# A change to a kernel

A Trainium2 kernel in raw Bass. Each change is traced through the code before it is run; then its result is given, and at the end why.

## The inputs

From the reference program:

~~~python
kernel_name = 'mk_adj_preln_d2_adj_r2_6ce142'
_drawn_inputs = setup_inputs
def setup_inputs(seed: int=0):
    np.random.seed(seed)
    _w = jnp.asarray
    def _rec_inputs():
        import jax
        import jax.numpy as jnp
        _gk = jax.random.key(seed)
        x = -0.0002928 + 1 * jax.random.normal(jax.random.fold_in(_gk, 1), (4096, 256), jnp.float32)
        _w = (1.0 + jnp.arange(4096, dtype=jnp.float32)) ** (-0.5)
        _w = _w / _w.mean()
        _pij = jnp.clip(0.000488281 * _w[:, None] * _w[None, :], 0.0, 1.0)
        _a = jax.random.uniform(jax.random.fold_in(_gk, 2), (4096, 4096)) < _pij
        _af = _a.astype(jnp.float32)
        adj = _af
        return (x, adj)
    x, adj = _rec_inputs()
    def _L0_gnn_setup():
        import jax, jax.numpy as jnp
        import numpy as np
        N = 4096
        D_IN = 256
        HEADS = 8
        DPH = 256 // HEADS
        EDGE_P = 0.01
        key = jax.random.key(seed)
        k1, k2, k3 = jax.random.split(key, 3)
        H = jax.random.normal(k1, (N, D_IN), dtype=jnp.float32)
        adj = (jax.random.uniform(k2, (N, N)) < EDGE_P).astype(jnp.float32)
        limit = float(np.sqrt(6.0 / (D_IN + DPH)))
        W = jax.random.uniform(k3, (HEADS, D_IN, DPH), jnp.float32, -limit, limit)
        b = jnp.zeros((HEADS, DPH), jnp.float32)
        return {'H': H, 'adj': adj, 'W': W, 'b': b}
    _L0_gnn_all = _L0_gnn_setup()
    _L0_gnn_in = {k: v for k, v in _L0_gnn_all.items() if k in ('W', 'b')}
    del _L0_gnn_all
    def _L1_gnn_setup():
        import jax, jax.numpy as jnp
        import numpy as np
        N = 4096
        DIN = 256
        DOUT = 256
        key = jax.random.key(seed)
        k1, k2, k3 = jax.random.split(key, 3)
        H_in = jax.random.normal(k1, (N, DIN), dtype=jnp.float32)
        u = jax.random.uniform(k2, (N, N), dtype=jnp.float32)
        upper = (u < 0.005).astype(jnp.float32)
        upper = jnp.triu(upper, k=1)
        A = upper + upper.T
        limit = np.sqrt(6.0 / (DIN + DOUT)).astype(np.float32)
        W = jax.random.uniform(k3, (DIN, DOUT), dtype=jnp.float32, minval=-limit, maxval=limit)
        return {'H_in': H_in, 'A': A, 'W': W}
    _L1_gnn_all = _L1_gnn_setup()
    _L1_gnn_in = {k: v for k, v in _L1_gnn_all.items() if k in ('W',)}
    del _L1_gnn_all
    return {'x': x, 'adj': adj, 'L0_gnn_W': _L0_gnn_in['W'], 'L0_gnn_b': _L0_gnn_in['b'], 'L1_gnn_W': _L1_gnn_in['W']}
def setup_inputs(seed=0):
    import zlib
    import numpy as np
    out = dict(_drawn_inputs(seed))
    spreads = {'L0_gnn_b': (0.0, 0.1)}
    factors = {}
    for name, (base, spread) in spreads.items():
        noise = np.random.default_rng([zlib.crc32(name.encode()), seed]).standard_normal(out[name].shape)
        drawn = base * np.exp(spread * noise) if base else spread * noise
        out[name] = jnp.asarray(drawn.astype(out[name].dtype))
    for name, factor in factors.items():
        out[name] = (out[name] * factor).astype(out[name].dtype)
    return out
~~~

## The kernel

This version passes the check below. Lines that stand in the diff are not repeated here, as marked.

~~~python
from contextlib import ExitStack
import concourse.bass as bass
from concourse import mybir
from concourse.alu_op_type import AluOpType as ALU
DT = mybir.dt
ACT = mybir.ActivationFunctionType
P = 128
N = 4096
D = 256
BLOCKS = N // P
CHUNK = 512
CHUNKS = N // CHUNK
BATCH = CHUNK // P
GROUP_BLOCKS = 2
GROUP = GROUP_BLOCKS * CHUNK
GROUPS = BLOCKS // GROUP_BLOCKS
STAGES = 4
RING = 8
KEPT_FIRST, KEPT_LAST = 1, CHUNKS - 2
KEPT = KEPT_LAST - KEPT_FIRST + 1
ALL0 = CHUNKS * GROUPS
CHECKS0 = KEPT * GROUPS
H_SCALE = 2.0 ** 11
A_UNIT = 2.0 ** -14
S_UNSCALE = 1.0 / (H_SCALE * A_UNIT)
# ... lines 26 to 36 stand in the diff
        self.engine, self.sem, self.base, self.count = engine, sem, 0, 0
    def step(self, instruction):
        instruction.then_inc(self.sem, 1)
        self.count += 1
    def settle(self):
        self.engine.wait_ge(self.sem, self.base + self.count)
    def link(self, instruction):
        self.step(instruction)
        self.settle()
def build(nc, x_in, adj_in, w0_in, w1_in, b_in, out):
    with ExitStack() as ctx:
        def sb(name, shape, dt):
            return ctx.enter_context(nc.sbuf_tensor(name, shape, dt))
        def sem(name):
            return ctx.enter_context(nc.semaphore(name))
        kept = sb("kept", [P, KEPT * GROUPS * GROUP], DT.float8e5)
        ring = sb("ring", [P, RING * GROUP], DT.float8e5)
        stage = sb("stage", [P, STAGES, GROUP], DT.float32)
        hsplit = sb("hsplit", [P, BLOCKS, 2, D], DT.float16)
        xs = sb("xs", [P, BLOCKS, D], DT.float32)
        w = sb("w", [P, 2, D], DT.float32)
        st = sb("st", [P, 2, CHUNK], DT.float32)
        bias = sb("bias", [P, D], DT.float32)
# ... lines 60 to 67 stand in the diff
        bn = sb("bn", [P, BATCH, 6], DT.float32)
        mean_twice = sb("mean_twice", [P, 2, BATCH], DT.float32)
        mean_diff = sb("mean_diff", [P, BATCH], DT.float32)
        m2_sum = sb("m2_sum", [P, BATCH], DT.float32)
        radicand = sb("radicand", [P, 2, CHUNKS, 2 * BATCH], DT.float32)
        root = sb("root", [P, 2, CHUNKS, 2 * BATCH], DT.float32)
        inv = sb("inv", [P, 2, CHUNKS, 2 * BATCH], DT.float32)
        newton = sb("newton", [P, 2 * BATCH], DT.float32)
# ... lines 76 to 83 stand in the diff
        ring16 = ring[:].bitcast(DT.uint16)
        ring32 = ring[:].bitcast(DT.uint32)
        eye32 = eye8[:].bitcast(DT.uint32)
        x_loaded = [sem(f"x_loaded{b}") for b in range(CHUNKS)]
        staged = [sem(f"staged{s}") for s in range(STAGES)]
        w_loaded = sem("w_loaded")
        bias_loaded = sem("bias_loaded")
        cast_done = sem("cast_done")
        check_done = sem("check_done")
        deg_added = sem("deg_added")
        edge_sums = sem("edge_sums")
        pe_groups = sem("pe_groups")
        s_evacuated = sem("s_evacuated")
        w_product = sem("w_product")
        w_read = sem("w_read")
        degrees_read = sem("degrees_read")
        radicand_ready = sem("radicand_ready")
        root_ready = sem("root_ready")
        norm_ready = sem("norm_ready")
        h_ready = sem("h_ready")
        split_ready = sem("split_ready")
        biased = sem("biased")
        consts = sem("consts")
        diag_added = sem("diag_added")
        out_ready = sem("out_ready")
        stored = sem("stored")
        dve_step = sem("dve_step")
        block = ctx.enter_context(nc.Block())
        def tile8(c, g):
            if KEPT_FIRST <= c <= KEPT_LAST:
                o = ((c - KEPT_FIRST) * GROUPS + g) * GROUP
                return kept[:, o:o + GROUP]
            s = g % RING
# ... lines 117 to 124 stand in the diff
                    sp.nop(nofuse=True)
                    sp.wait_ge(check_done, checks)
                src = adj_in[c, :, g * GROUP:(g + 1) * GROUP] if isinstance(c, int) else \
                    adj_in[bass.ds(c, 1), :, g * GROUP:(g + 1) * GROUP].rearrange("a p f -> (a p) f")
                sp.dma_start(stage[:, s, :], src).then_inc(staged[s], 16)
            def load_x(b):
# ... lines 131 to 204 stand in the diff
            act.activation(eye8[:], eye[:], ACT.Copy, scale=A_UNIT, saturate=False).then_inc(diag_added, 1)
            def cast(layer, c, g):
                n = load_index(layer, c, g)
                act.wait_ge(staged[n % STAGES], 16 * (n // STAGES + 1))
                if not KEPT_FIRST <= c <= KEPT_LAST:
                    u = ring_use(layer, c, g) - RING
# ... lines 211 to 218 stand in the diff
                k = 4 if layer == 0 else 8
                act.wait_ge(radicand_ready, layer * CHUNKS + b + 1)
                nc.scalar.activation(root[:, layer, b, 0:k], radicand[:, layer, b, 0:k], ACT.Sqrt
                                     ).then_inc(root_ready, 1)
            def normalise(layer, b):
                act.wait_ge(norm_ready, layer * CHUNKS + b + 1)
                if layer * CHUNKS + b >= 2:
                    act.wait_ge(split_ready, layer * CHUNKS + b - 1)
                for j in range(BATCH):
                    m = b * BATCH + j
                    last = nc.scalar.activation(hfull[:, b % 2, j, :], xs[:, m, :], ACT.Relu,
                                                bias=norm_bias[:, layer, m:m + 1], scale=norm_scale[:, layer, m:m + 1])
# ... lines 231 to 250 stand in the diff
                        evacuate(0, c - 1)
                    if g == 13:
                        square_roots(1, c - 1)
            for g in range(GROUPS):
                cast(0, CHUNKS - 1, g)
                if g == 7:
                    evacuate(0, CHUNKS - 2)
                if g == 9:
# ... lines 259 to 272 stand in the diff
            for c in range(CHUNKS - 1):
                evacuate(1, c)
            for g in range(RING, GROUPS):
                cast(1, CHUNKS - 1, g)
            evacuate(1, CHUNKS - 1)
        @block.vector
        def _(dve):
            chain = Chain(dve, dve_step)
            def statistics(layer, b):
                turn = b % 2 if layer == 0 else 0
                if layer == 0 and b > 0:
                    dve.wait_ge(radicand_ready, b)
                if layer == 0 and b > 1:
                    dve.wait_ge(norm_ready, b - 1)
                for j in range(BATCH):
                    chain.step(nc.vector.bn_stats(bn[:, j, :], block_of(xs, b * BATCH + j)))
                mean_even, m2_even, mean_odd, m2_odd = (bn[:, :, i] for i in (1, 2, 4, 5))
                chain.settle()
                chain.step(nc.vector.tensor_tensor(mean_twice[:, turn], mean_even, mean_odd, ALU.add))
                chain.step(nc.vector.tensor_tensor(mean_diff[:], mean_even, mean_odd, ALU.subtract))
                chain.step(nc.vector.tensor_tensor(m2_sum[:], m2_even, m2_odd, ALU.add))
                chain.settle()
                chain.step(nc.vector.scalar_tensor_tensor(out=mean_diff[:], in0=mean_diff[:], scalar=0.25,
                                                          in1=mean_diff[:], op0=ALU.mult, op1=ALU.mult))
                chain.step(nc.vector.tensor_scalar(m2_sum[:], m2_sum[:], 1.0 / D, EPS, ALU.mult, ALU.add))
                chain.settle()
                nc.vector.tensor_tensor(part_of(radicand, layer, b, 0, BATCH), m2_sum[:], mean_diff[:], ALU.add
                                        ).then_inc(radicand_ready, 1)
            def block_of(t, m):
                return t[:, m, :] if isinstance(m, int) else t[:, bass.ds(m, 1), :].rearrange("p a d -> p (a d)")
            def part_of(t, layer, b, lo, hi):
                v = t[:, layer]
                return v[:, b, lo:hi] if isinstance(b, int) else \
                    v[:, bass.ds(b, 1), lo:hi].rearrange("p a d -> p (a d)")
# ... lines 307 to 331 stand in the diff
                    dve.wait_ge(pe_groups, (CHUNKS - 1) * GROUPS + 2 * b + 2)
# ... lines 333 to 340 stand in the diff
                column = bad[:, index:index + 1] if isinstance(index, int) else bad[:, bass.ds(index, 1)]
# ... lines 342 to 349 stand in the diff
                elif KEPT_FIRST <= c <= KEPT_LAST:
# ... lines 351 to 423 stand in the diff
                    epilogue0(CHUNKS - 2)
                if g == 9:
# ... lines 426 to 442 stand in the diff
            epilogue1(0)
            with dve.Fori(1, CHUNKS - 2) as c:
                epilogue1(c)
            for g in range(8, 12):
                check1(CHUNKS - 1, g)
            epilogue1(CHUNKS - 2)
            for g in range(12, GROUPS):
                check1(CHUNKS - 1, g)
            epilogue1(CHUNKS - 1)
        @block.gpsimd
        def _(pool):
            pool.memset(eye[:], 0.0).then_inc(consts, 1)
            pool.wait_ge(consts, 1)
            pool.affine_select(out=eye[:], in_=eye[:], compare_op=ALU.not_equal, fill=1.0, base=0,
                               pattern=[[-1, P]], channel_multiplier=1).then_inc(consts, 1)
            pool.memset(per_edge[:], 1.0 / BYTE_UNIT).then_inc(consts, 1)
            pool.wait_ge(bias_loaded, 16)
            for b in range(CHUNKS):
                rows = xs[:, b * BATCH:(b + 1) * BATCH, :]
                pool.wait_ge(h_ready, b + 1)
                pool.tensor_tensor(rows, rows, bias[:].unsqueeze(1).to_broadcast([P, BATCH, D]), ALU.add
                                   ).then_inc(biased, 1)
            diagonals = BATCH
            step = (CHUNK + P) // 4
            def add_eye(words, base):
                for j in range(diagonals):
                    o = base + j * step
                    d = words[:, o:o + P // 4] if isinstance(o, int) else words[:, bass.ds(o, P // 4)]
                    last = nc.gpsimd.tensor_tensor(d, d, eye32, ALU.add)
                last.then_inc(diag_added, 1)
            pool.wait_ge(diag_added, 1)
            pool.wait_ge(cast_done, ALL0 + 2)
            add_eye(ring32, 0)
            with pool.Fori(KEPT_FIRST, KEPT_LAST + 1) as c:
                tile_words = GROUP // 4
                add_eye(kept32, (c - KEPT_FIRST) * (GROUPS * tile_words) + c * (2 * tile_words))
            for b in range(CHUNKS - 1):
                pool.wait_ge(out_ready, b + 1)
                pool.dma_start(out[:, b * BATCH * D:(b + 1) * BATCH * D],
                               xs[:, b * BATCH:(b + 1) * BATCH, :].rearrange("p j d -> p (j d)")).then_inc(stored, 16)
            pool.wait_ge(cast_done, ALL0 + 2 * GROUPS)
            add_eye(ring32, (GROUPS - 2) % RING * (GROUP // 4))
            b = CHUNKS - 1
            pool.wait_ge(out_ready, b + 1)
            pool.dma_start(out[:, b * BATCH * D:(b + 1) * BATCH * D],
                           xs[:, b * BATCH:(b + 1) * BATCH, :].rearrange("p j d -> p (j d)")).then_inc(stored, 16)
            pool.wait_ge(stored, 16 * CHUNKS)
def kernel(x, adj, L0_gnn_W, L0_gnn_b, L1_gnn_W):
    import numpy as np
    import concourse.bacc as bacc
    from concourse.bass_utils import run_bass_kernel_spmd
    x, adj, w0, b0, w1 = (np.asarray(a) for a in (x, adj, L0_gnn_W, L0_gnn_b, L1_gnn_W))
    arrays = {
        "x_in": np.ascontiguousarray(x.reshape(BLOCKS, P, D).transpose(1, 0, 2)).reshape(P, BLOCKS * D),
        "adj_in": np.ascontiguousarray(adj.reshape(CHUNKS, CHUNK, BLOCKS, P).transpose(0, 3, 2, 1)
                                       ).reshape(CHUNKS, P, BLOCKS * CHUNK),
        "w0_in": np.ascontiguousarray(w0.transpose(1, 0, 2)).reshape(D, D),
        "w1_in": np.ascontiguousarray(w1),
        "b_in": np.ascontiguousarray(b0).reshape(D),
    }
    nc = bacc.Bacc("TRN2", target_bir_lowering=False, num_devices=1)
    ins = [nc.dram_tensor(k, v.shape, DT.float32, kind="ExternalInput").ap() for k, v in arrays.items()]
    out = nc.dram_tensor("out", (P, BLOCKS * D), DT.float32, kind="ExternalOutput").ap()
    build(nc, *ins, out)
    r = run_bass_kernel_spmd(nc, [arrays], core_ids=[0])
    return np.ascontiguousarray(r.results[0]["out"].reshape(P, BLOCKS, D).transpose(1, 0, 2)).reshape(N, D)
~~~

## The check

Each version is built for the chip and then run in the instruction-level simulator with its race detector on. The run must end, and the outputs must be finite and agree with the reference within bounds. A version can fail by a data race, a semaphore race, a deadlock, NaN or inf, wrong values, a read of memory that it has not written, or a refusal by the build. The simulator fills memory that was never written with NaN and refuses most reads of bytes that still belong to an earlier tile.

## Change 1, to the kernel above

~~~diff
--- before.py
+++ after.py
@@ -26,11 +26,13 @@
 EPS = 1e-5
 BYTE_UNIT = 4.0
 STEPS0 = (BATCH + 5) + 6 + 1
+def position(c, g):
+    return 2 * g + c if isinstance(c, int) and c < 2 else c * GROUPS + g
 def ring_use(layer, c, g):
     return (2 * layer + (c != 0)) * GROUPS + g
 def load_index(layer, c, g):
     if layer == 0:
-        return c * GROUPS + g
+        return position(c, g)
     return ALL0 + (c != 0) * GROUPS + g
 class Chain:
     def __init__(self, engine, sem):
@@ -60,8 +62,8 @@
         hfull = sb("hfull", [P, 2, BATCH, D], DT.float32)
         bad_out = sb("bad_out", [P, GROUP], DT.uint8)
         bad = sb("bad", [P, ALL0], DT.float32)
-        byte_sum = sb("byte_sum", [P, GROUP // 2], DT.uint16)
-        edge_sum = sb("edge_sum", [P, CHUNK], DT.bfloat16)
+        byte_sum = sb("byte_sum", [P, 2, GROUP // 2], DT.uint16)
+        edge_sum = sb("edge_sum", [P, 2, CHUNK], DT.bfloat16)
         per_edge = sb("per_edge", [P, 1], DT.bfloat16)
         eye = sb("eye", [P, P], DT.float32)
         eye8 = sb("eye8", [P, P], DT.float8e5)
@@ -76,8 +78,8 @@
         norm_scale = sb("norm_scale", [P, 2, BLOCKS], DT.float32)
         norm_bias = sb("norm_bias", [P, 2, BLOCKS], DT.float32)
         ps_s = [[ctx.enter_context(nc.psum_tensor(f"ps_s{a}{q}", [P, CHUNK], DT.float32)) for q in range(2)]
-                for a in range(2)]
-        ps_w = [ctx.enter_context(nc.psum_tensor(f"ps_w{j}", [P, CHUNK], DT.float32)) for j in range(BATCH)]
+                for a in range(3)]
+        ps_w = [ctx.enter_context(nc.psum_tensor(f"ps_w{j}", [P, CHUNK], DT.float32)) for j in range(2)]
         ps_deg = ps_w[0][:, D:D + BATCH]
         kept16 = kept[:].bitcast(DT.uint16)
         kept32 = kept[:].bitcast(DT.uint32)
@@ -117,8 +119,8 @@
             return ring[:, s * GROUP:(s + 1) * GROUP]
         @block.sync
         def _(sp):
-            def load(c, g, casts, checks=None):
-                s = g % STAGES
+            def load(c, g, n, casts, checks=None):
+                s = n % STAGES
                 if casts is not None:
                     sp.wait_ge(cast_done, casts)
                 if checks is not None:
@@ -131,74 +133,98 @@
                 sp.dma_start(xs[:, b * BATCH:(b + 1) * BATCH, :],
                              x_in[:, b * BATCH * D:(b + 1) * BATCH * D].rearrange("p (j d) -> p j d", d=D)
                              ).then_inc(x_loaded[b], 16)
+            def load_w(w_in):
+                sp.dma_start(w[:], w_in.rearrange("(q p) e -> p q e", p=P)).then_inc(w_loaded, 16)
+            def free_of(n):
+                before = n - STAGES
+                return (None, None) if before < 0 else (before + 1, before // 2 + 1 if before % 2 else None)
             load_x(0)
+            for n in range(2 * GROUPS):
+                load(n % 2, n // 2, n, *free_of(n))
+                if n % 4 == 1 and n // 4 + 1 < CHUNKS:
+                    load_x(n // 4 + 1)
+                if n == 3:
+                    sp.dma_start(bias[:], b_in.partition_broadcast(P)).then_inc(bias_loaded, 16)
+                if n == 15:
+                    load_w(w0_in)
             for g in range(GROUPS):
-                load(0, g, g - STAGES + 1 if g >= STAGES else None)
-                if g % 2 == 0 and g // 2 + 1 < CHUNKS:
-                    load_x(g // 2 + 1)
-                if g == 1:
-                    sp.dma_start(bias[:], b_in.partition_broadcast(P)).then_inc(bias_loaded, 16)
-                if g == 7:
-                    sp.dma_start(w[:], w0_in.rearrange("(q p) e -> p q e", p=P)).then_inc(w_loaded, 16)
+                n = 2 * GROUPS + g
+                load(2, g, n, *(free_of(n) if g < STAGES else (n - STAGES + 1, GROUPS + g - STAGES + 1)))
+            with sp.Fori(3, KEPT_LAST + 1) as c:
+                for g in range(GROUPS):
+                    load(c, g, g, c * GROUPS + (g - STAGES + 1), (c - 1) * GROUPS + (g - STAGES + 1))
             for g in range(GROUPS):
-                load(1, g, GROUPS + g - STAGES + 1, g - STAGES + 1 if g >= STAGES else None)
-            with sp.Fori(2, KEPT_LAST + 1) as c:
+                n = load_index(0, CHUNKS - 1, g)
+                load(CHUNKS - 1, g, n, n - STAGES + 1, min(CHECKS0, CHECKS0 + g - STAGES + 1))
+            for c in (0, CHUNKS - 1):
                 for g in range(GROUPS):
-                    load(c, g, c * GROUPS + (g - STAGES + 1), (c - 1) * GROUPS + (g - STAGES + 1))
-            for g in range(GROUPS):
-                load(CHUNKS - 1, g, (CHUNKS - 1) * GROUPS + g - STAGES + 1, min(CHECKS0, CHECKS0 + g - STAGES + 1))
-            for i, c in enumerate((0, CHUNKS - 1)):
-                for g in range(GROUPS):
-                    load(c, g, ALL0 + i * GROUPS + g - STAGES + 1, max(CHECKS0, CHECKS0 + i * GROUPS + g - STAGES + 1))
-                    if c == 0 and g == 8:
+                    n = load_index(1, c, g)
+                    load(c, g, n, n - STAGES + 1, max(CHECKS0, CHECKS0 + n - ALL0 - STAGES + 1))
+                    if c == 0 and g == 4:
                         sp.wait_ge(w_product, CHUNKS * BATCH)
-                        sp.dma_start(w[:], w1_in.rearrange("(q p) e -> p q e", p=P)).then_inc(w_loaded, 16)
+                        load_w(w1_in)
         @block.tensor
         def _(pe):
             def w_products(layer, c):
                 pe.wait_ge(s_evacuated, layer * (2 * CHUNKS) + 2 * (c + 1))
                 pe.wait_ge(w_loaded, layer * 16 + 16)
+                def degrees():
+                    pe.wait_ge(edge_sums, c + 1)
+                    for i in range(BATCH):
+                        nc.tensor.matmul(ps_deg[:, i:i + 1], edge_sum[:, c % 2, i * P:(i + 1) * P], per_edge[:],
+                                         start=True, stop=True)
                 for j in range(BATCH):
-                    if c > 0:
-                        pe.wait_ge(w_read, layer * (CHUNKS * BATCH) + ((c - 1) * BATCH + j + 1))
-                    if j == 0 and c > 0:
-                        pe.wait_ge(degrees_read, c)
-                    if j == 0:
+                    if j >= 2 or c > 0:
+                        pe.wait_ge(w_read, layer * (CHUNKS * BATCH) + (c * BATCH + j - 1))
+                    if j == 2:
+                        pe.wait_ge(degrees_read, c + 1)
+                    if j == 0 and isinstance(layer, int):
+                        if layer == 0:
+                            degrees()
+                    elif j == 0:
                         with pe.If(layer == 0):
-                            pe.wait_ge(edge_sums, c + 1)
-                            for i in range(BATCH):
-                                nc.tensor.matmul(ps_deg[:, i:i + 1], edge_sum[:, i * P:(i + 1) * P], per_edge[:],
-                                                 start=True, stop=True)
+                            degrees()
                     for q in range(2):
-                        last = nc.tensor.matmul(ps_w[j][:, 0:D], st[:, q, j * P:(j + 1) * P], w[:, q, :],
+                        last = nc.tensor.matmul(ps_w[j % 2][:, 0:D], st[:, q, j * P:(j + 1) * P], w[:, q, :],
                                                 start=q == 0, stop=q == 1)
                     last.then_inc(w_product, 1)
-            if True:
-                pe.wait_ge(consts, 3)
-                with pe.Fori(0, 2) as layer:
-                    for c in range(CHUNKS):
-                        for g in range(GROUPS):
-                            if c == 0 and g % 2 == 0:
-                                pe.wait_ge(split_ready, layer * CHUNKS + (g // 2 + 1))
-                            if g // 2 == c:
-                                pe.wait_ge(diag_added, layer * (c + 1) + 1)
-                            pe.wait_ge(cast_done, c * GROUPS + g + 1)
-                            if not KEPT_FIRST <= c <= KEPT_LAST:
-                                again = ALL0 - (c != 0) * KEPT * GROUPS
-                                pe.wait_ge(cast_done, layer * again + (c * GROUPS + g + 1))
-                            pe.nop(nofuse=True)
-                            for i in range(GROUP_BLOCKS):
-                                m = g * GROUP_BLOCKS + i
-                                for q in range(2):
-                                    for part in range(2):
-                                        last = nc.tensor.matmul(
-                                            ps_s[c % 2][q][:], hsplit[:, m, part, q * P:(q + 1) * P],
-                                            tile8(c, g)[:, i * CHUNK:(i + 1) * CHUNK],
-                                            start=m == 0 and part == 0, stop=m == BLOCKS - 1 and part == 1)
-                            last.then_inc(pe_groups, 1)
-                            if c > 0 and g == 1:
-                                w_products(layer, c - 1)
-                    w_products(layer, CHUNKS - 1)
+            def products(layer, c, g):
+                if c == 0 and g % 2 == 0:
+                    pe.wait_ge(split_ready, layer * CHUNKS + (g // 2 + 1))
+                if g // 2 == c:
+                    pe.wait_ge(diag_added, layer * (c + 1) + 1)
+                pe.wait_ge(cast_done, position(c, g) + 1)
+                if not KEPT_FIRST <= c <= KEPT_LAST:
+                    again = load_index(1, c, g) - load_index(0, c, g)
+                    pe.wait_ge(cast_done, layer * again + (position(c, g) + 1))
+                pe.nop(nofuse=True)
+                for i in range(GROUP_BLOCKS):
+                    m = g * GROUP_BLOCKS + i
+                    for q in range(2):
+                        for part in range(2):
+                            last = nc.tensor.matmul(
+                                ps_s[c % 3][q][:], hsplit[:, m, part, q * P:(q + 1) * P],
+                                tile8(c, g)[:, i * CHUNK:(i + 1) * CHUNK],
+                                start=m == 0 and part == 0, stop=m == BLOCKS - 1 and part == 1)
+                last.then_inc(pe_groups, 1)
+            pe.wait_ge(consts, 3)
+            with pe.Fori(0, 2) as layer:
+                for g in range(GROUPS):
+                    products(layer, 0, g)
+                    if g == 0:
+                        with pe.If(layer == 1):
+                            w_products(0, CHUNKS - 1)
+                    products(layer, 1, g)
+                for c in range(2, CHUNKS):
+                    for g in range(GROUPS):
+                        products(layer, c, g)
+                        if c == 2 and g == 1:
+                            w_products(layer, 0)
+                        if c == 2 and g == 6:
+                            w_products(layer, 1)
+                        if c > 2 and g == 1:
+                            w_products(layer, c - 1)
+            w_products(1, CHUNKS - 1)
         @block.scalar
         def _(act):
             act.wait_ge(consts, 2)
@@ -211,8 +237,8 @@
                     if u >= 0:
                         ulayer, rest = divmod(u, 2 * GROUPS)
                         uc, ug = (CHUNKS - 1) * (rest // GROUPS), rest % GROUPS
-                        act.wait_ge(pe_groups, (ulayer * CHUNKS + uc) * GROUPS + ug + 1)
-                        act.wait_ge(deg_added, min(ALL0, (ulayer * CHUNKS + uc) * GROUPS + ug + 1))
+                        act.wait_ge(pe_groups, ulayer * ALL0 + position(uc, ug) + 1)
+                        act.wait_ge(deg_added, min(ALL0, ulayer * ALL0 + position(uc, ug) + 1))
                 nc.scalar.activation(tile8(c, g), stage[:, n % STAGES, :], ACT.Copy, scale=A_UNIT,
                                      saturate=False).then_inc(cast_done, 1)
             def square_roots(layer, b):
@@ -231,20 +257,34 @@
                 last.then_inc(h_ready, 1)
             def evacuate(layer, c):
                 k = layer * CHUNKS + c
-                act.wait_ge(pe_groups, (k + 1) * GROUPS)
+                act.wait_ge(pe_groups, layer * ALL0 + position(c, GROUPS - 1) + 1)
                 if k > 0:
                     act.wait_ge(w_product, BATCH * k)
                 for q in range(2):
-                    nc.scalar.activation(st[:, q, :], ps_s[c % 2][q][:], ACT.Copy, scale=S_UNSCALE
+                    nc.scalar.activation(st[:, q, :], ps_s[c % 3][q][:], ACT.Copy, scale=S_UNSCALE
                                          ).then_inc(s_evacuated, 1)
             square_roots(0, 0)
+            normalise(0, 0)
             for b in range(CHUNKS):
                 cast(0, 0, 2 * b)
+                cast(0, 1, 2 * b)
                 if b + 1 < CHUNKS:
                     square_roots(0, b + 1)
-                normalise(0, b)
                 cast(0, 0, 2 * b + 1)
-            for c in range(1, CHUNKS - 1):
+                if b + 1 < CHUNKS:
+                    normalise(0, b + 1)
+                cast(0, 1, 2 * b + 1)
+            for g in range(GROUPS):
+                cast(0, 2, g)
+                if g == 2:
+                    evacuate(0, 0)
+                if g == 6:
+                    evacuate(0, 1)
+                if g == 10:
+                    square_roots(1, 0)
+                if g == 15:
+                    square_roots(1, 1)
+            for c in range(3, CHUNKS - 1):
                 for g in range(GROUPS):
                     cast(0, c, g)
                     if g == 7:
@@ -259,14 +299,18 @@
                     square_roots(1, CHUNKS - 2)
                 if g in (10, 12, 14):
                     normalise(1, (g - 10) // 2)
-            for g in range(RING):
+            for g in range(STAGES):
                 cast(1, 0, g)
-                if g % 2 == 0:
-                    normalise(1, 3 + g // 2)
+                if g < 2:
+                    normalise(1, 3 + g)
             evacuate(0, CHUNKS - 1)
+            normalise(1, 5)
             square_roots(1, CHUNKS - 1)
-            normalise(1, CHUNKS - 1)
-            for g in range(RING, GROUPS):
+            cast(1, 0, STAGES)
+            normalise(1, 6)
+            cast(1, 0, STAGES + 1)
+            normalise(1, 7)
+            for g in range(STAGES + 2, GROUPS):
                 cast(1, 0, g)
             for g in range(RING):
                 cast(1, CHUNKS - 1, g)
@@ -307,25 +351,33 @@
             def four_of(t, layer, b):
                 v = t[:, layer, :]
                 return v[:, b * BATCH:(b + 1) * BATCH] if isinstance(b, int) else v[:, bass.ds(b * BATCH, BATCH)]
-            def scales(layer, b):
+            def scales(layer, b, between=()):
+                between = list(between)
+                def link(instruction):
+                    chain.step(instruction)
+                    if between:
+                        between.pop(0)()
+                    chain.settle()
                 k = BATCH * (layer + 1)
                 rad, iv = part_of(radicand, layer, b, 0, k), part_of(inv, layer, b, 0, k)
                 nw = newton[:, 0:k]
                 dve.wait_ge(root_ready, b + (layer * CHUNKS + 1))
-                chain.link(nc.vector.reciprocal(iv, part_of(root, layer, b, 0, k)))
-                chain.link(nc.vector.tensor_tensor(nw, iv, iv, ALU.mult))
-                chain.link(nc.vector.tensor_tensor(nw, nw, rad, ALU.mult))
-                chain.link(nc.vector.tensor_scalar(nw, nw, -0.5, 1.5, ALU.mult, ALU.add))
-                chain.link(nc.vector.tensor_tensor(iv, iv, nw, ALU.mult))
+                link(nc.vector.reciprocal(iv, part_of(root, layer, b, 0, k)))
+                link(nc.vector.tensor_tensor(nw, iv, iv, ALU.mult))
+                link(nc.vector.tensor_tensor(nw, nw, rad, ALU.mult))
+                link(nc.vector.tensor_scalar(nw, nw, -0.5, 1.5, ALU.mult, ALU.add))
+                link(nc.vector.tensor_tensor(iv, iv, nw, ALU.mult))
                 if layer == 0:
-                    chain.link(nc.vector.tensor_scalar(four_of(norm_scale, 0, b), iv, H_SCALE, None, ALU.mult))
+                    link(nc.vector.tensor_scalar(four_of(norm_scale, 0, b), iv, H_SCALE, None, ALU.mult))
                 else:
-                    chain.link(nc.vector.scalar_tensor_tensor(
+                    link(nc.vector.scalar_tensor_tensor(
                         out=four_of(norm_scale, 1, b), in0=part_of(inv, 1, b, 0, BATCH), scalar=H_SCALE,
                         in1=part_of(inv, 1, b, BATCH, 2 * BATCH), op0=ALU.mult, op1=ALU.mult))
                 nc.vector.scalar_tensor_tensor(
                     out=four_of(norm_bias, layer, b), in0=mean_twice[:, b % 2 if layer == 0 else 0], scalar=-0.5,
                     in1=four_of(norm_scale, layer, b), op0=ALU.mult, op1=ALU.mult).then_inc(norm_ready, 1)
+                for work in between:
+                    work()
             def split(layer, b):
                 dve.wait_ge(h_ready, layer * CHUNKS + b + 1)
                 if layer == 1:
@@ -333,8 +385,8 @@
                 high, low = (hsplit[:, b * BATCH:(b + 1) * BATCH, i, :] for i in range(2))
                 chain.link(nc.vector.tensor_copy(high, hfull[:, b % 2]))
                 nc.vector.tensor_tensor(low, hfull[:, b % 2], high, ALU.subtract).then_inc(split_ready, 1)
-            def check(index, g, staged_count):
-                s = g % STAGES
+            def check(index, n, staged_count):
+                s = n % STAGES
                 dve.wait_ge(staged[s], staged_count)
                 if not (isinstance(index, int) and index == 0):
                     dve.wait_ge(check_done, index)
@@ -342,8 +394,8 @@
                 nc.vector.scalar_tensor_tensor(out=bad_out[:], in0=stage[:, s, :], scalar=1.0, in1=stage[:, s, :],
                                                op0=ALU.is_equal, op1=ALU.not_equal, accum_out=column
                                                ).then_inc(check_done, 1)
-            def add_degrees(c, g):
-                dve.wait_ge(cast_done, c * GROUPS + (g + 1))
+            def add_degrees(c, g, turn):
+                dve.wait_ge(cast_done, position(c, g) + 1)
                 words = GROUP // 2
                 if not isinstance(c, int):
                     tile = kept16[:, bass.ds(c * (GROUPS * words) + (g - GROUPS * KEPT_FIRST) * words, words)]
@@ -351,73 +403,89 @@
                     tile = kept16[:, ((c - KEPT_FIRST) * GROUPS + g) * words:((c - KEPT_FIRST) * GROUPS + g + 1) * words]
                 else:
                     tile = ring16[:, g % RING * words:(g % RING + 1) * words]
+                total = byte_sum[:, turn]
                 if g == 0:
-                    if not (isinstance(c, int) and c == 0):
-                        dve.wait_ge(edge_sums, c)
-                    nc.vector.tensor_copy(byte_sum[:], tile).then_inc(deg_added, 1)
+                    if not (isinstance(c, int) and c < 2):
+                        dve.wait_ge(edge_sums, c - 1)
+                    nc.vector.tensor_copy(total, tile).then_inc(deg_added, 1)
                 else:
-                    dve.wait_ge(deg_added, c * GROUPS + g)
-                    nc.vector.tensor_tensor(byte_sum[:], byte_sum[:], tile, ALU.add).then_inc(deg_added, 1)
-            def fold_degrees(c):
+                    dve.wait_ge(deg_added, position(c, g) - (isinstance(c, int) and c < 2))
+                    nc.vector.tensor_tensor(total, total, tile, ALU.add).then_inc(deg_added, 1)
+            def fold_degrees(c, turn):
                 half = GROUP // 4
-                dve.wait_ge(deg_added, c * GROUPS + GROUPS)
-                chain.link(nc.vector.tensor_tensor(byte_sum[:, 0:half], byte_sum[:, 0:half], byte_sum[:, half:],
-                                                   ALU.add))
-                nc.vector.tensor_copy(edge_sum[:], byte_sum[:, 0:half].bitcast(DT.uint8)).then_inc(edge_sums, 1)
+                low, high = byte_sum[:, turn, 0:half], byte_sum[:, turn, half:]
+                dve.wait_ge(deg_added, position(c, GROUPS - 1) + 1)
+                chain.link(nc.vector.tensor_tensor(low, low, high, ALU.add))
+                nc.vector.tensor_copy(edge_sum[:, turn], low.bitcast(DT.uint8)).then_inc(edge_sums, 1)
             def epilogue0(c):
                 dve.wait_ge(biased, c + 1)
+                dve.wait_ge(w_product, c * BATCH + 1)
+                nc.vector.tensor_scalar(part_of(radicand, 1, c, BATCH, 2 * BATCH), ps_deg, 1.0, None, ALU.add
+                                        ).then_inc(degrees_read, 1)
                 for j in range(BATCH):
                     dve.wait_ge(w_product, c * BATCH + (j + 1))
                     rows = block_of(xs, c * BATCH + j)
-                    nc.vector.tensor_tensor(rows, ps_w[j][:, 0:D], rows, ALU.add).then_inc(w_read, 1)
-                dve.wait_ge(w_read, c * BATCH + BATCH)
+                    nc.vector.tensor_tensor(rows, ps_w[j % 2][:, 0:D], rows, ALU.add).then_inc(w_read, 1)
                 dve.wait_ge(radicand_ready, c + CHUNKS)
                 dve.wait_ge(norm_ready, c + CHUNKS)
-                nc.vector.tensor_scalar(part_of(radicand, 1, c, BATCH, 2 * BATCH), ps_deg, 1.0, None, ALU.add
-                                        ).then_inc(degrees_read, 1)
+                dve.wait_ge(w_read, c * BATCH + BATCH)
+                dve.nop(nofuse=True)
                 statistics(1, c)
             def epilogue1(c):
                 if not (isinstance(c, int) and c == 0):
                     dve.wait_ge(out_ready, c)
                 for j in range(BATCH):
                     dve.wait_ge(w_product, c * BATCH + (CHUNKS * BATCH + j + 1))
-                    nc.vector.tensor_scalar(hfull[:, 0, j, :], ps_w[j][:, 0:D], part_of(inv, 1, c, BATCH + j, BATCH + j + 1),
+                    nc.vector.tensor_scalar(hfull[:, 0, j, :], ps_w[j % 2][:, 0:D], part_of(inv, 1, c, BATCH + j, BATCH + j + 1),
                                             0.0, ALU.mult, ALU.max).then_inc(w_read, 1)
                 dve.wait_ge(w_read, c * BATCH + (CHUNKS * BATCH + BATCH))
                 rows = xs[:, c * BATCH:(c + 1) * BATCH, :] if isinstance(c, int) else xs[:, bass.ds(c * BATCH, BATCH), :]
                 nc.vector.tensor_tensor(rows, hfull[:, 0], rows, ALU.add).then_inc(out_ready, 1)
-            for b in range(CHUNKS + 2):
-                if b < CHUNKS:
-                    dve.wait_ge(x_loaded[b], 16)
-                    statistics(0, b)
-                if 1 <= b <= CHUNKS:
-                    scales(0, b - 1)
-                if b >= 2:
-                    split(0, b - 2)
-                    add_degrees(0, 2 * (b - 2))
-                    add_degrees(0, 2 * (b - 2) + 1)
-            fold_degrees(0)
-            def chunk0(c, staged_base):
+            dve.wait_ge(x_loaded[0], 16)
+            statistics(0, 0)
+            scales(0, 0)
+            for b in range(CHUNKS):
+                split(0, b)
+                work = []
+                for g in (2 * b, 2 * b + 1):
+                    n = position(1, g)
+                    work.append(lambda g=g, n=n: check(g, n, 16 * (n // STAGES + 1)))
+                    work.append(lambda g=g: add_degrees(0, g, 0))
+                    work.append(lambda g=g: add_degrees(1, g, 1))
+                if b + 1 < CHUNKS:
+                    dve.wait_ge(x_loaded[b + 1], 16)
+                    statistics(0, b + 1)
+                    work.pop(0)()
+                    scales(0, b + 1, work[:3])
+                    work = work[3:]
+                for piece in work:
+                    piece()
+            fold_degrees(0, 0)
+            fold_degrees(1, 1)
+            def checked_chunk(c, turn, staged_base):
                 for g in range(GROUPS):
                     check((c - 1) * GROUPS + g, g, staged_base + 16 * (g // STAGES + 1))
-                    add_degrees(c, g)
-                    if g == 3 and not (isinstance(c, int) and c == 1):
+                    add_degrees(c, g, turn)
+                    if isinstance(c, int) and c == 2:
+                        if g == 6:
+                            epilogue0(0)
+                        if g == 9:
+                            scales(1, 0)
+                    elif g == 3:
                         scales(1, c - 2)
                     if g == 12:
                         epilogue0(c - 1)
-                fold_degrees(c)
-            chunk0(1, 16 * GROUPS // STAGES)
+                fold_degrees(c, turn)
+            checked_chunk(2, 0, 2 * 16 * GROUPS // STAGES)
             before = chain.count
-            per_chunk = None
-            with dve.Fori(2, KEPT_LAST + 1) as c:
-                chain.base, chain.count = 0, 0
-                per_chunk = STEPS0
-                chain.base = c * per_chunk + (before - 2 * per_chunk)
-                chunk0(c, c * (16 * GROUPS // STAGES))
-                assert chain.count == per_chunk, chain.count
-            chain.base, chain.count = 0, before + (KEPT_LAST - 1) * per_chunk
+            with dve.Fori(3, KEPT_LAST, 2) as c:
+                chain.base, chain.count = (c - 3) * STEPS0 + before, 0
+                checked_chunk(c, 1, c * (16 * GROUPS // STAGES))
+                checked_chunk(c + 1, 0, (c + 1) * (16 * GROUPS // STAGES))
+                assert chain.count == 2 * STEPS0, chain.count
+            chain.base, chain.count = 0, before + (KEPT_LAST - 2) * STEPS0
             for g in range(GROUPS):
-                add_degrees(CHUNKS - 1, g)
+                add_degrees(CHUNKS - 1, g, 1)
                 if g == 1:
                     scales(1, CHUNKS - 3)
                 if g == 8:
@@ -426,17 +494,22 @@
                     scales(1, CHUNKS - 2)
                 if g in (11, 13, 15):
                     split(1, (g - 11) // 2)
-            fold_degrees(CHUNKS - 1)
+            fold_degrees(CHUNKS - 1, 1)
             def check1(c, g):
                 n = load_index(1, c, g)
-                check(CHECKS0 + n - ALL0, n % STAGES, 16 * (n // STAGES + 1))
-            for b in range(3, CHUNKS - 1):
-                split(1, b)
-                check1(0, b - 3)
+                check(CHECKS0 + n - ALL0, n, 16 * (n // STAGES + 1))
+            for g in range(STAGES):
+                check1(0, g)
+                if g == 1:
+                    split(1, 3)
+            split(1, 4)
             epilogue0(CHUNKS - 1)
+            split(1, 5)
             scales(1, CHUNKS - 1)
-            split(1, CHUNKS - 1)
-            for g in range(4, GROUPS):
+            split(1, 6)
+            check1(0, STAGES)
+            split(1, 7)
+            for g in range(STAGES + 1, GROUPS):
                 check1(0, g)
             for g in range(8):
                 check1(CHUNKS - 1, g)
~~~

### Trace

1. Hunks in order:
- `position`, `load_index`: chunks 0 and 1 interleave as 2g+c.
- `byte_sum`, `edge_sum`: gain a two-slot axis.
- `ps_s` three pairs, `ps_w` two tiles.
- sync: interleaved loads, `free_of`; the w1 load moves to g == 4.
- tensor: `degrees`, `w_products` on `ps_w[j % 2]`, `products` on `ps_s[c % 3]`, an If for the last layer-0 product.
- scalar: ring waits use `position`; cast, `normalise` and `evacuate` are reordered.
- vector: `scales` takes `between`; `add_degrees` and `fold_degrees` take `turn`; `epilogue0` reads degrees first; the Fori steps by 2; the tail is reordered.

2. Space. PSUM is 6 + 2 = 8 banks of 2 KiB, exactly full. SBUF bytes: kept 98304, ring 8192, stage 16384, hsplit 32768, xs 32768, w 2048, st 4096, bias 1024, hfull 8192, bad_out 1024, bad 512, byte_sum 2048, edge_sum 2048, per_edge 2, eye 512, eye8 128, bn 96, mean_twice 32, mean_diff and m2_sum 32, radicand, root and inv 1536, newton 32, norm_scale and norm_bias 512. The sum is 212290. The Trainium skill's SBUF page gives about 208 KiB usable, 212992 if exact. A few hundred bytes remain, so it fits, narrowly; small builder constants could still fit.

3. Stage slots. For n = 5, `free_of` gives before = 1: casts 2, checks 1. Position 1 is (1,0), check index 0, so that is right. n = 6 gives casts 3 and no check, and position 2 is chunk 0, unchecked in layer 0. n = 35: before = 31, casts 32, checks 16. Chunk 2, g = 4: casts 33, checks 17. Chunk 7, g = 0: checks 93, and (6,12) is index 92. n = 132: checks 97, and n = 128 is index 96. Staged targets agree: chunk 2 starts at base 128 = 8 fills of 16. ACT casts in order 4b, 4b+1, 4b+2, 4b+3, matching n, so `cast_done` targets hold.

4. First-phase progress. DVE in trip b: `split(0, b)`, `statistics(0, b+1)`, check(1,2b), then `scales` with two adds and a check between. Does any inserted wait need something later? ACT's `square_roots(0, b+1)` needs only statistics and casts 4b, 4b+1; the adds need those same casts. Load n = 4b+1 needs check count 2b-1, already reached in trip b-1; n = 4b+3 needs 2b, also reached. `normalise(0, b+1)` waits for split_ready b. The inserted pieces never touch `chain`, so `settle` still covers its own step.

5. Degrees. Increments go (0,g), (1,g). add(0,g) waits 2g-1, the count after (0,g-1); add(1,g) waits 2g, after (1,g-1). Folds wait 31 and 32. For chunk c >= 2 at g == 0, `edge_sums` >= c-1 means fold c-2, the same turn's last reader, is complete. Fold 2 overwrites `edge_sum[:, 0]`; `epilogue0(0)` has already waited for w_product 1, which follows PE's degrees(0). Turns are 3→1, 4→0, 5→1, 6→0, 7→1, equal to PE's `c % 2`.

6. Ring. cast(0,0,8) waits pe_groups 1 and deg_added 1. cast(0,7,0) has u = 8, uc = 0, ug = 8, target 17, matching products(0,8). cast(1,0,9) waits 131, products(0,1) of layer 1. cast(1,7,7) waits 128+31. The `again` arithmetic for c = 0 gives 129+g in layer 1, exactly after cast n = 128+g.

7. `ps_s` reuse. Chunk 3 writes pair 0 after w_products(0) waited for its evacuation at c == 2, g == 1. Chunk 4 writes pair 1 after the g == 6 call. At the layer change chunk 7 sits in pair 1, and products(1,0) would overwrite it. The If runs `w_products(0, CHUNKS - 1)`, waiting `s_evacuated` 16, before that; products(0,0) uses pair 0, emptied earlier.

8. `ps_w` reuse. Chunk c, j = 0 waits w_read 4c-1, covering the previous j = 2 read of bank 0; j = 1 waits 4c. j = 2 waits 4c+1 and degrees_read c+1, so DVE finishes both bank-0 reads. DVE on bank 0 and PE on bank 1 are separate banks. Layer 1, c = 0 skips w_read for j = 0, 1. Is the layer-0 chunk-7 read ordered? PE passed split_ready 16 at g = 14; split(1,7) follows `epilogue0(7)`'s wait for w_read 32 on DVE. Ordered. The first_mm of j = 0 clears bits, not the degree data, and nothing accumulates there afterward.

9. Chunk 2 deadlock test. ACT stops after cast(2,2) for pe_groups 31, whose casts exist. After cast(2,6) it waits w_product 4; PE needs w_read 1 and degrees_read 1 from `epilogue0(0)`, placed after add(2,6), whose cast precedes the stop. `scales(1, 0)` at g = 9 needs the root after cast(2,10); load 42 needs checks 23, and 26 are done. PE then stalls in w_products(1) until DVE g = 12; no chunk-2 cast needs PE, and square_roots(1,1) at g = 15 follows.

10. Loop. `dve.Fori(3, KEPT_LAST, 2)` visits 3 and 5, covering chunks 3 to 6. Steps per chunk are 9 + 6 + 1 = 16 = STEPS0, so the assertion sees 32; afterward count is before + 64. Chunk 3 scales(1,1) and epilogue0(2) find roots and norms from earlier.

11. Layer turn. SP stops after n = 132 for w_product 32. That needs evacuate(0,7), which follows casts 128..131 and normalise(1,3), (1,4); and `epilogue0(7)`, after check1(0,0..3), split(1,3), (1,4). All use loads up to 131. Pool's first diagonal needs cast_done 130. Then normalise(1,5), root 7, cast 132, normalise(1,6) meet split_ready 12 and 13; scales(1,7) follows split(1,5), and normalise(1,7) needs 14. No circle.

12. Layer-1 tail. w_products(1,0) waits for `epilogue1(0)` after check1(7,7), with cast 151 issued before the evacuations. Checks (7,8..11) need loads 152..155, at most casts 152, available. cast(1,7,10) needs products(7,2), behind w_products(1,6), served by `epilogue1(6)`, which needs only checks to g = 11. Pool's last diagonal waits on out_ready 7, before PE's g = 14.

13. `epilogue0` writes radicand's degree half before statistics; does ACT see it? `radicand_ready` comes from a later DVE instruction, behind settled chain steps, and the Trainium skill gives the DVE queue as strict FIFO, each op starting after the pipe empties. The w_read wait precedes bn_stats, held by `dve.nop(nofuse=True)`, so xs is complete.

14. Nothing traced leads to a failure. The riskiest new access is products(1,0) of layer 1 into chunk 7's pair, closed by `pe.wait_ge(s_evacuated, layer * (2 * CHUNKS) + 2 * (c + 1))` in the If. What remains at risk is the thin SBUF margin and long wait cycles. The forecast is a pass.

Verdict before the run: it passes the check (chance of passing: 83 in 100).

### Result

The version passed the check.

## Why change 1 passed

A near version deadlocked:

~~~text
DeadlockException: Deadlock detected!
simulate(): machine quiescent with 21 timeline(s) still parked — deadlock:
  core 0 I-2388: parked on SemWait { wait: SyncWait { sync_type: semaphore, id: 125, ant_name: Some("norm_ready"), wait_mode: sem_ge_imm, wait_value: Some(2), wait_reg: None }, receive_overhead_ns: 8 }
  core 0 I-3065: parked on SemWait { wait: SyncWait { sync_type: semaphore, id: 114, ant_name: Some("cast_done"), wait_mode: sem_ge_imm, wait_value: Some(4), wait_reg: None }, receive_overhead_ns: 11 }
[cut]
~~~

From that version to this one:

~~~diff
--- before.py
+++ after.py
@@ -457,8 +457,8 @@
                     statistics(0, b + 1)
                     work.pop(0)()
-                    scales(0, b + 1, work)
-                else:
-                    for w_ in work:
-                        w_()
+                    scales(0, b + 1, work[:3])
+                    work = work[3:]
+                for piece in work:
+                    piece()
             fold_degrees(0, 0)
             fold_degrees(1, 1)
~~~

The tightest place is the software interleave of DVE's `scales(0, b + 1, ...)` with ACT's casts. ACT issues `cast(0, 0, 2 * b + 1)`, then `normalise(0, b + 1)`, then `cast(0, 1, 2 * b + 1)`. `normalise` blocks on `norm_ready` b+2, which only the last instruction of `scales(0, b + 1)` raises. So nothing run inside `scales` may need more than 4b+3 casts.

`scales(0, b + 1, work[:3])` keeps to that. It inserts add_degrees(0, 2b), needing cast_done 4b+1; add_degrees(1, 2b), needing 4b+2; and the check of position 4b+3, which needs staged data, not a cast. `for piece in work: piece()` runs the other two adds after `norm_ready`.

The near version passed all five remaining pieces. With six `link` calls, all five came before the `norm_ready` increment, the last being add_degrees(1, 2b+1), which waits for cast_done 4b+4. At b = 0 that is cast_done 4, and ACT sits at norm_ready 2 before that cast. The message shows exactly these: I-3065 parked on cast_done 4 and I-2388 on norm_ready 2. The message does not print their engines; DVE and ACT respectively are likely. The rule comes from the code: each in-order stream waits for an increment queued behind the other's wait.

The trace in hindsight. The forecast was right. Step 4 decided it: only two adds and a check lie inside `scales`, and the adds need casts issued before `square_roots(0, b + 1)`. It did not name the bound, cast 4b+4 queued behind `normalise`. Step 13 is false in "each op starting after the pipe empties": the Trainium skill's VectorE page says an op that is not held starts earlier, and that the drain makes no same-engine read-after-write safe. The bytes of step 2 recount to 212290, with a few hundred left of about 208 KiB. The result settles the fit, the step-9 and step-11 wait cycles, and the reuse of the `ps_s` and `ps_w` banks in the simulator; no chip run is shown.

To carry over. When work is interleaved into a dependency chain on one in-order engine, compare each inserted wait with where the other engine queues the matching increment, especially increments behind a wait for that chain's own result.
